# A change to a kernel

A Trainium2 kernel in raw Bass. Each change is traced through the code before it is run; then its result is given, and at the end why.

## The inputs

From the reference program:

~~~python
kernel_name = 'mk_prb_d1_jaxref_r8_69f707'
~~~

The reference program's inputs, by name, type and shape:

~~~text
L0_attn_x: float32 [16, 256, 128]
L0_attn_W: float32 [128, 128]
L0_attn_b: float32 [128]
L0_ffn_gate_w: float32 [8, 128]
L0_ffn_expert_bias: float32 [8]
L0_ffn_w_up: float32 [8, 176, 128]
L0_ffn_w_down: float32 [8, 128, 176]
L0_ffn_shared_w_up: float32 [176, 128]
L0_ffn_shared_w_down: float32 [128, 176]
~~~

## The kernel

This version passes the check below.

~~~python
from contextlib import ExitStack
import concourse.bass as bass
from concourse import mybir
ALU = mybir.AluOpType
ACT = mybir.ActivationFunctionType
F32 = mybir.dt.float32
BF16 = mybir.dt.bfloat16
I32 = mybir.dt.int32
U32 = mybir.dt.uint32
P = 128
D = 128
S = 256
E = 8
HID = 176
TAIL = HID - P
NH = E * HID
KT = NH // P
Q = 2
TILES = 4
CH = TILES * P
LN_EPS = 1e-5
ATT_EPS = 1e-7
W_AT, GATE_AT, B_AT, EB_AT, EARLY = 0, D, D + 32, D + 33, D + 33 + E
SUP_AT, SDOWN_AT, STAIL_AT, LATE = 0, 192, 192 + D, 192 + D + 2 * D
def moe_attention_kernel(nc, x, early, late, up, down, out):
    NCH = x.shape[0]
    with ExitStack() as ctx:
        def sb(name, shape, dt=F32):
            return ctx.enter_context(nc.sbuf_tensor(name, shape, dt))
        def ps(name, shape, dt=F32):
            return ctx.enter_context(nc.psum_tensor(name, shape, dt))
        def sem(name):
            return ctx.enter_context(nc.semaphore(name))
        early_sb = sb("early_sb", [P, EARLY])
        late_sb = sb("late_sb", [P, LATE])
        up_raw = sb("up_raw", [P, NH])
        down_raw = sb("down_raw", [P, KT, D])
        upT = sb("upT", [P, NH], BF16)
        downT = sb("downT", [P, KT, D], BF16)
        W_sb = early_sb[:, W_AT:W_AT + D]
        gateT = early_sb[:, GATE_AT:GATE_AT + 32]
        b_sb = early_sb[:, B_AT:B_AT + 1]
        ebias = early_sb[:, EB_AT:EB_AT + E]
        supT = late_sb[:, SUP_AT:SUP_AT + 192]
        sdown_main = late_sb[:, SDOWN_AT:SDOWN_AT + D]
        sdown_tail = late_sb[:, STAIL_AT:STAIL_AT + 2 * D]
        ident = sb("ident", [P, P])
        dist_i = sb("dist_i", [P, 3 * P], I32)
        dist = sb("dist", [P, 3 * P])
        inv_dist = sb("inv_dist", [P, 3 * P])
        decay = sb("decay", [P, 4 * P])
        iota_i = sb("iota_i", [P, E], I32)
        iota_e = sb("iota_e", [P, E])
        minus_half = sb("minus_half", [P, TILES])
        x_sb = sb("x_sb", [P, NCH, TILES, D])
        stats = sb("stats", [P, TILES, 6])
        meanvar = sb("meanvar", [P, 2, TILES, 2])
        var_eps = sb("var_eps", [P, TILES])
        rstd = sb("rstd", [P, 2, TILES])
        xn = sb("xn", [P, NCH, TILES, D + 2])
        xnT = sb("xnT", [P, 4, CH])
        xnTb = sb("xnTb", [P, 4, CH], BF16)
        projT = sb("projT", [P, 2, CH])
        weighted = sb("weighted", [P, 2, Q, 2 * S])
        probs = sb("probs", [P, 2, Q, 2 * S])
        rowsum = sb("rowsum", [P, Q, 2])
        rownorm = sb("rownorm", [P, Q, 2])
        resid = sb("resid", [P, 2, TILES, D])
        final = sb("final", [P, NCH, TILES, D])
        expneg = sb("expneg", [P, P])
        onep = sb("onep", [P, TILES, E])
        scores = sb("scores", [P, TILES, E])
        biased = sb("biased", [P, TILES, E])
        top8 = sb("top8", [P, TILES, E])
        top8_at = sb("top8_at", [P, TILES, E], U32)
        match = sb("match", [P, 2, TILES, E])
        chosen = sb("chosen", [P, TILES, E])
        gates = sb("gates", [P, 2, TILES, E])
        gated = sb("gated", [P, TILES, NH], BF16)
        hidden = sb("hidden", [P, TILES, NH], BF16)
        hiddenT = sb("hiddenT", [P, 2, TILES, KT, P], BF16)
        srelu = sb("srelu", [P, 2, CH + S])
        shidden = sb("shidden", [P, 2, CH + S])
        h_ps = ps("h_ps", [P, 3 * CH])
        dots_ps = [ps(f"dots{q}", [P, CH]) for q in range(Q)]
        small = ps("small", [P, CH])
        side = ps("side", [P, CH])
        out_ps = ps("out_ps", [P, CH])
        x_loaded = [sem(f"x_loaded{c}") for c in range(NCH)]
        early_loaded, late_loaded = sem("early_loaded"), sem("late_loaded")
        up_loaded, down_loaded = sem("up_loaded"), sem("down_loaded")
        up_cast, down_cast = sem("up_cast"), sem("down_cast")
        ident_step, ident_made = sem("ident_step"), sem("ident_made")
        iotas_made, ones_set, halves_set = sem("iotas_made"), sem("ones_set"), sem("halves_set")
        iota_e_made, decay_step, inverse_made, decay_made = (
            sem("iota_e_made"), sem("decay_step"), sem("inverse_made"), sem("decay_made"))
        stats_step, stats_ready, rstd_step, rstd_ready, xn_ready = (
            sem("stats_step"), sem("stats_ready"), sem("rstd_step"), sem("rstd_ready"), sem("xn_ready"))
        xT_made, xT_taken, xTb_ready = sem("xT_made"), sem("xT_taken"), sem("xTb_ready")
        logits_made, logits_taken = sem("logits_made"), sem("logits_taken")
        expT_made, expT_taken = sem("expT_made"), sem("expT_taken")
        proj_made, proj_taken = sem("proj_made"), sem("proj_taken")
        dots_made, dots_taken = sem("dots_made"), sem("dots_taken")
        tanh_done, exp_done, masked = sem("tanh_done"), sem("exp_done"), sem("masked")
        attn_made, attn_step, attn_taken = sem("attn_made"), sem("attn_step"), sem("attn_taken")
        topk_step, gates_ready = sem("topk_step"), sem("gates_ready")
        h_made, h_taken, squared = sem("h_made"), sem("h_taken"), sem("squared")
        hT_loaded = [[sem(f"hT_loaded{par}{t}") for t in range(TILES)] for par in range(2)]
        sup_made, sup_taken, sup_squared = sem("sup_made"), sem("sup_taken"), sem("sup_squared")
        out_made, final_ready, stored = sem("out_made"), sem("final_ready"), sem("stored")
        def wait(engine, s, value):
            if value > 0:
                engine.wait_ge(s, value)
        def hT_count(c):
            return 16 * (c // 2 + 1)
        block = ctx.enter_context(nc.Block())
        @block.sync
        def _(sp):
            def load_x(c):
                sp.dma_start(x_sb[:, c, :, :].rearrange("p t d -> p (t d)"), x[c, :, :]).then_inc(x_loaded[c], 16)
            def turn(c, t):
                sp.wait_ge(squared, TILES * c + t + 1)
                wait(sp, out_made, TILES * (c - 2) + t + 1)
                sp.dma_start_transpose(hiddenT[:, c % 2, t, :, :], hidden[:, t, :]).then_inc(hT_loaded[c % 2][t], 16)
            def store(c):
                sp.wait_ge(final_ready, c + 1)
                sp.dma_start(out[c, :, :], final[:, c, :, :].rearrange("p t d -> p (t d)")).then_inc(stored, 16)
            load_x(0)
            load_x(1)
            sp.dma_start(late_sb[:, :], late).then_inc(late_loaded, 16)
            for c in range(2, NCH):
                load_x(c)
            for k in range(1, NCH + 2):
                if k - 1 < NCH:
                    turn(k - 1, 0)
                    turn(k - 1, 1)
                    turn(k - 1, 2)
                if k >= 2:
                    store(k - 2)
                if k - 1 < NCH:
                    turn(k - 1, 3)
            sp.wait_ge(stored, 16 * NCH)
        @block.gpsimd
        def _(pool):
            g = nc.gpsimd
            g.memset(minus_half[:, :], -0.5).then_inc(halves_set, 1)
            g.memset(ident[:, :], 0.0).then_inc(ident_step, 1)
            pool.wait_ge(ident_step, 1)
            g.affine_select(out=ident[:, :], in_=ident[:, :], compare_op=ALU.not_equal, fill=1.0, base=0,
                            pattern=[[-1, P]], channel_multiplier=1).then_inc(ident_made, 1)
            g.iota(dist_i[:, 0:2 * P], pattern=[[1, 2 * P]], base=0, channel_multiplier=-1).then_inc(iotas_made, 1)
            g.iota(dist_i[:, 2 * P:3 * P], pattern=[[1, P]], base=-P, channel_multiplier=-1).then_inc(iotas_made, 1)
            g.iota(iota_i[:, :], pattern=[[1, E]], base=0, channel_multiplier=0).then_inc(iotas_made, 1)
            def rsqrt(c):
                wait(pool, rstd_ready, c)
                pool.wait_ge(stats_ready, c + 1)
                g.tensor_scalar(var_eps[:, :], meanvar[:, c % 2, :, 1], LN_EPS, None, ALU.add).then_inc(rstd_step, 1)
                pool.wait_ge(rstd_step, c + 1)
                if c == 0:
                    pool.wait_ge(halves_set, 1)
                wait(pool, xn_ready, TILES * (c - 1))
                g.tensor_tensor(rstd[:, c % 2, :], var_eps[:, :], minus_half[:, :], ALU.pow).then_inc(rstd_ready, 1)
            def finish_decay():
                pool.wait_ge(inverse_made, 1)
                for at in (3, 0):
                    g.affine_select(out=decay[:, at * P:(at + 1) * P], in_=decay[:, 0:P],
                                    compare_op=ALU.not_equal, fill=0.0, base=0, pattern=[[-1, P]],
                                    channel_multiplier=1).then_inc(decay_made, 1)
            def narrow(c):
                pool.wait_ge(xT_taken, c + 1)
                wait(pool, h_made, TILES * (c - 3))
                g.tensor_copy(xnTb[:, c % 4, :], xnT[:, c % 4, :]).then_inc(xTb_ready, 1)
            def mask(c, q):
                pool.wait_ge(exp_done, Q * c + q + 1)
                own = probs[:, c % 2, q, :].rearrange("p (n s) -> p n s", s=P)[:, 0:4:3, :]
                g.affine_select(out=own, in_=own, compare_op=ALU.not_equal, fill=0.0, base=0,
                                pattern=[[0, 2], [-1, P]], channel_multiplier=1).then_inc(masked, 1)
            def square_shared(c, part):
                pool.wait_ge(sup_taken, 2 * c + part + 1)
                wait(pool, out_made, TILES * (c - 1))
                cols = slice(0, CH) if part == 0 else slice(CH, CH + S)
                g.tensor_tensor(shidden[:, c % 2, cols], srelu[:, c % 2, cols], srelu[:, c % 2, cols], ALU.mult
                                ).then_inc(sup_squared, 1)
            def cast_down():
                pool.wait_ge(down_loaded, 16)
                g.tensor_copy(downT[:, :, :], down_raw[:, :, :]).then_inc(down_cast, 1)
            rsqrt(0)
            g.memset(xn[:, :, :, D:D + 2], 1.0).then_inc(ones_set, 1)
            for k in range(0, NCH + 1):
                if k + 1 < NCH:
                    rsqrt(k + 1)
                if k == 0:
                    finish_decay()
                if k < NCH:
                    narrow(k)
                if k >= 1:
                    square_shared(k - 1, 0)
                    square_shared(k - 1, 1)
                if k < NCH:
                    mask(k, 0)
                    mask(k, 1)
                if k == 0:
                    cast_down()
        @block.scalar
        def _(act):
            a = nc.scalar
            act.dma_start(early_sb[:, :], early).then_inc(early_loaded, 16)
            act.dma_start(up_raw[:, :], up).then_inc(up_loaded, 16)
            act.dma_start(down_raw[:, :, :].rearrange("p k d -> p (k d)"), down).then_inc(down_loaded, 16)
            def cast_up():
                act.wait_ge(up_loaded, 16)
                a.activation(upT[:, :], up_raw[:, :], ACT.Copy).then_inc(up_cast, 1)
            def take_xT(c):
                act.wait_ge(xT_made, c + 1)
                wait(act, sup_made, 2 * (c - 3))
                wait(act, dots_made, Q * (c - 3))
                wait(act, xTb_ready, c - 3)
                a.activation(xnT[:, c % 4, :], small[:, :], ACT.Copy).then_inc(xT_taken, 1)
            def exp_logits(c):
                act.wait_ge(logits_made, c + 1)
                wait(act, expT_made, c)
                a.activation(expneg[:, :], small[:, 0:P], ACT.Exp, scale=-1.0).then_inc(logits_taken, 1)
            def take_proj(c):
                act.wait_ge(proj_made, c + 1)
                wait(act, dots_made, Q * (c - 1))
                a.activation(projT[:, c % 2, :], small[:, :], ACT.Identity, bias=b_sb).then_inc(proj_taken, 1)
            def take_tanh(c, q):
                act.wait_ge(dots_taken, Q * c + q + 1)
                a.activation(weighted[:, c % 2, q, :], weighted[:, c % 2, q, :], ACT.Tanh).then_inc(tanh_done, 1)
            def take_exp(c, q):
                act.wait_ge(tanh_done, Q * c + q + 1)
                wait(act, attn_made, Q * (c - 2) + q + 1)
                a.activation(probs[:, c % 2, q, :], weighted[:, c % 2, q, :], ACT.Exp).then_inc(exp_done, 1)
            def relu_shared(c, part):
                act.wait_ge(sup_made, 2 * c + part + 1)
                wait(act, sup_squared, 2 * (c - 1))
                n = CH if part == 0 else S
                a.activation(srelu[:, c % 2, part * CH:part * CH + n], side[:, 0:n], ACT.Relu).then_inc(sup_taken, 1)
            def square(c, t):
                act.wait_ge(h_taken, TILES * c + t + 1)
                if c >= 1:
                    act.wait_ge(hT_loaded[(c - 1) % 2][t], hT_count(c - 1))
                a.activation(hidden[:, t, :], gated[:, t, :], ACT.Square).then_inc(squared, 1)
            for k in range(0, NCH + 1):
                f, c = k, k - 1
                if c >= 0:
                    square(c, 0)
                if f < NCH:
                    take_xT(f)
                    exp_logits(f)
                if k == 0:
                    cast_up()
                if c >= 0:
                    square(c, 1)
                if f < NCH:
                    if f == 0:
                        act.wait_ge(early_loaded, 16)
                    take_proj(f)
                if c >= 0:
                    relu_shared(c, 0)
                    square(c, 2)
                    relu_shared(c, 1)
                if f < NCH:
                    take_tanh(f, 0)
                    take_exp(f, 0)
                if c >= 0:
                    square(c, 3)
                if f < NCH:
                    take_tanh(f, 1)
                    take_exp(f, 1)
        @block.vector
        def _(dve):
            v = nc.vector
            def decay_distance():
                dve.wait_ge(iotas_made, 2)
                v.scalar_tensor_tensor(out=dist[:, :], in0=dist_i[:, :], scalar=-1.0, in1=dist_i[:, :],
                                       op0=ALU.mult, op1=ALU.max).then_inc(decay_step, 1)
                dve.wait_ge(iotas_made, 3)
                v.tensor_copy(iota_e[:, :], iota_i[:, :]).then_inc(iota_e_made, 1)
                dve.wait_ge(decay_step, 1)
                v.tensor_scalar(inv_dist[:, :], dist[:, :], ATT_EPS, None, ALU.add).then_inc(decay_step, 1)
            def decay_inverse():
                dve.wait_ge(decay_step, 2)
                v.reciprocal(decay[:, 0:3 * P], inv_dist[:, :]).then_inc(inverse_made, 1)
            def norm_stats(c):
                dve.wait_ge(x_loaded[c], 16)
                for t in range(TILES):
                    v.bn_stats(stats[:, t, :], x_sb[:, c, t, :]).then_inc(stats_step, 1)
                dve.wait_ge(stats_step, TILES * (c + 1))
                for t in range(TILES):
                    last = v.bn_aggr(meanvar[:, c % 2, t, :], stats[:, t, :])
                last.then_inc(stats_ready, 1)
            def normalize(c):
                dve.wait_ge(rstd_ready, c + 1)
                dve.wait_ge(stats_ready, c + 1)
                for t in range(TILES):
                    v.tensor_scalar(xn[:, c, t, 0:D], x_sb[:, c, t, :], meanvar[:, c % 2, t, 0:1],
                                    rstd[:, c % 2, t:t + 1], ALU.subtract, ALU.mult).then_inc(xn_ready, 1)
            K = 13
            def then(c, k):
                dve.wait_ge(topk_step, K * c + k)
            def route_scores(c):
                dve.wait_ge(expT_made, c + 1)
                v.tensor_scalar(onep[:, :, :], small[:, 0:P].rearrange("p (t e) -> p t e", t=TILES)[:, :, 0:E],
                                1.0, None, ALU.add).then_inc(expT_taken, 1)
                dve.wait_ge(expT_taken, c + 1)
                v.reciprocal(scores[:, :, :], onep[:, :, :]).then_inc(topk_step, 1)
                if c == 0:
                    dve.wait_ge(early_loaded, 16)
                then(c, 1)
                bias = ebias.rearrange("p (a e) -> p a e", a=1).to_broadcast([P, TILES, E])
                v.tensor_tensor(biased[:, :, :], scores[:, :, :], bias, ALU.add).then_inc(topk_step, 1)
            def route_top(c):
                then(c, 2)
                for t in range(TILES):
                    v.max(top8[:, t, :], biased[:, t, :]).then_inc(topk_step, 1)
                then(c, 6)
                for t in range(TILES):
                    v.max_index(top8_at[:, t, :], top8[:, t, :], biased[:, t, :]).then_inc(topk_step, 1)
            def route_match(c):
                if c == 0:
                    dve.wait_ge(iota_e_made, 1)
                then(c, 10)
                for j in range(2):
                    experts = iota_e[:, :].rearrange("p (a e) -> p a e", a=1).to_broadcast([P, TILES, E])
                    v.tensor_tensor(match[:, j, :, :], experts,
                                    top8_at[:, :, j:j + 1].to_broadcast([P, TILES, E]),
                                    ALU.is_equal).then_inc(topk_step, 1)
            def route_gates(c):
                then(c, 12)
                v.tensor_tensor(chosen[:, :, :], match[:, 0, :, :], match[:, 1, :, :], ALU.add).then_inc(topk_step, 1)
                then(c, 13)
                wait(dve, h_taken, TILES * (c - 1))
                v.tensor_tensor(gates[:, c % 2, :, :], chosen[:, :, :], scores[:, :, :], ALU.mult
                                ).then_inc(gates_ready, 1)
            def weigh(c, q):
                if c == 0 and q == 0:
                    dve.wait_ge(decay_made, 2)
                dve.wait_ge(dots_made, Q * c + q + 1)
                wait(dve, exp_done, Q * (c - 2) + q + 1)
                v.tensor_tensor(weighted[:, c % 2, q, :], dots_ps[q][:, :], decay[:, :], ALU.mult
                                ).then_inc(dots_taken, 1)
            def gate(c, t):
                dve.wait_ge(h_made, TILES * c + t + 1)
                if t == 0:
                    dve.wait_ge(gates_ready, c + 1)
                wait(dve, squared, TILES * (c - 1) + t + 1)
                share = gates[:, c % 2, t, :].rearrange("p (e a) -> p e a", a=1).to_broadcast([P, E, HID])
                v.scalar_tensor_tensor(out=gated[:, t, :].rearrange("p (e h) -> p e h", e=E),
                                       in0=h_ps[:, 0:NH].rearrange("p (e h) -> p e h", e=E), scalar=0.0, in1=share,
                                       op0=ALU.max, op1=ALU.mult).then_inc(h_taken, 1)
            def attend(c, q):
                dve.wait_ge(attn_made, Q * c + q + 1)
                sums = side[:, 0:2 * (D + 1)].rearrange("p (t n) -> p t n", t=2)[:, :, D]
                v.tensor_scalar(rowsum[:, q, :], sums, ATT_EPS, None, ALU.add).then_inc(attn_step, 1)
                dve.wait_ge(attn_step, 2 * (Q * c + q) + 1)
                v.reciprocal(rownorm[:, q, :], rowsum[:, q, :]).then_inc(attn_step, 1)
                dve.wait_ge(attn_step, 2 * (Q * c + q) + 2)
                for t in range(2):
                    last = v.scalar_tensor_tensor(
                        out=resid[:, c % 2, 2 * q + t, :], in0=side[:, t * (D + 1):t * (D + 1) + D],
                        scalar=rownorm[:, q, t:t + 1], in1=x_sb[:, c, 2 * q + t, :],
                        op0=ALU.mult, op1=ALU.add)
                last.then_inc(attn_taken, 1)
            def finish(c):
                dve.wait_ge(out_made, TILES * (c + 1))
                dve.wait_ge(attn_taken, Q * (c + 1))
                v.tensor_tensor(final[:, c, :, :].rearrange("p t d -> p (t d)"), out_ps[:, :],
                                resid[:, c % 2, :, :].rearrange("p t d -> p (t d)"), ALU.add
                                ).then_inc(final_ready, 1)
            norm_stats(0)
            normalize(0)
            decay_distance()
            decay_inverse()
            for k in range(0, NCH + 2):
                g, f, c, o = k + 1, k, k - 1, k - 2
                mid = 0 <= c < NCH
                if g < NCH:
                    norm_stats(g)
                if mid:
                    gate(c, 0)
                    attend(c, 0)
                if g < NCH:
                    normalize(g)
                if mid:
                    gate(c, 1)
                    attend(c, 1)
                if f < NCH:
                    route_scores(f)
                    route_top(f)
                if mid:
                    gate(c, 2)
                if f < NCH:
                    route_match(f)
                    weigh(f, 0)
                    route_gates(f)
                if mid:
                    gate(c, 3)
                if f < NCH:
                    weigh(f, 1)
                if o >= 0:
                    finish(o)
        @block.tensor
        def _(pe):
            t_ = nc.tensor
            def transpose_x(c):
                if c == 0:
                    pe.wait_ge(ident_made, 1)
                wait(pe, proj_taken, c)
                for t in range(TILES):
                    pe.wait_ge(xn_ready, TILES * c + t + 1)
                    last = t_.transpose(small[:, t * P:(t + 1) * P], xn[:, c, t, 0:D], ident[:, :])
                last.then_inc(xT_made, 1)
            def logits(c):
                if c == 0:
                    pe.wait_ge(early_loaded, 16)
                pe.wait_ge(xT_taken, c + 1)
                for t in range(TILES):
                    last = t_.matmul(small[32 * t:32 * t + 32, 0:P], gateT, xnT[:, c % 4, t * P:(t + 1) * P],
                                     start=True, stop=True)
                last.then_inc(logits_made, 1)
            def transpose_exp(c):
                pe.wait_ge(logits_taken, c + 1)
                t_.transpose(small[:, 0:P], expneg[:, :], ident[:, :]).then_inc(expT_made, 1)
            def project(c):
                pe.wait_ge(expT_taken, c + 1)
                t_.matmul(small[:, :], W_sb, xnT[:, c % 4, :], start=True, stop=True).then_inc(proj_made, 1)
            def dots(c, q):
                pe.wait_ge(proj_taken, c + 1)
                wait(pe, dots_taken, Q * (c - 1) + q + 1)
                for k in range(2):
                    at = q * S + k * P
                    last = t_.matmul(dots_ps[q][:, k * S:(k + 1) * S], xnT[:, c % 4, at:at + P],
                                     projT[:, c % 2, q * S:(q + 1) * S], start=True, stop=True)
                last.then_inc(dots_made, 1)
            def attend(c, q):
                pe.wait_ge(masked, Q * c + q + 1)
                if c == 0 and q == 0:
                    pe.wait_ge(ones_set, 1)
                if q == 0:
                    wait(pe, sup_taken, 2 * c)
                else:
                    pe.wait_ge(attn_taken, Q * c + 1)
                for t in range(2):
                    for k in range(2):
                        last = t_.matmul(side[:, t * (D + 1):(t + 1) * (D + 1)],
                                         probs[:, c % 2, q, k * S + t * P:k * S + (t + 1) * P],
                                         xn[:, c, 2 * q + k, 0:D + 1], start=(k == 0), stop=(k == 1))
                last.then_inc(attn_made, 1)
            def shared_main(c):
                if c == 0:
                    pe.wait_ge(late_loaded, 16)
                pe.wait_ge(attn_taken, Q * (c + 1))
                t_.matmul(side[:, :], supT[:, 0:P], xnT[:, c % 4, :], start=True, stop=True).then_inc(sup_made, 1)
            def shared_tail(c):
                pe.wait_ge(sup_taken, 2 * c + 1)
                for h in range(2):
                    last = t_.matmul(side[64 * h:64 * h + 64, 0:S], supT[:, P:P + 64],
                                     xnT[:, c % 4, h * S:(h + 1) * S], start=True, stop=True)
                last.then_inc(sup_made, 1)
            def up_tile(c, t):
                if c == 0 and t == 0:
                    pe.wait_ge(up_cast, 1)
                if t == 0:
                    pe.wait_ge(xTb_ready, c + 1)
                wait(pe, h_taken, TILES * c + t)
                for at in range(0, NH, CH):
                    to = min(at + CH, NH)
                    last = t_.matmul(h_ps[:, at:to], xnTb[:, c % 4, t * P:(t + 1) * P], upT[:, at:to],
                                     start=True, stop=True)
                last.then_inc(h_made, 1)
            def shared_down(c):
                pe.wait_ge(sup_squared, 2 * (c + 1))
                wait(pe, final_ready, c)
                pairs = out_ps[:, :].rearrange("p (h t d) -> p h t d", h=2, t=2)
                for i in range(2):
                    at = CH + i * P
                    t_.matmul(pairs[:, :, i, :], shidden[:, c % 2, at:at + P], sdown_tail, start=(i == 0), stop=False,
                              skip_group_check=True)
                for t in range(TILES):
                    t_.matmul(out_ps[:, t * P:(t + 1) * P], shidden[:, c % 2, t * P:(t + 1) * P], sdown_main,
                              start=False, stop=False, skip_group_check=True)
            def down_tile(c, t):
                if c == 0 and t == 0:
                    pe.wait_ge(down_cast, 1)
                pe.wait_ge(hT_loaded[c % 2][t], hT_count(c))
                for j in range(KT):
                    last = t_.matmul(out_ps[:, t * P:(t + 1) * P], hiddenT[:, c % 2, t, j, :], downT[:, j, :],
                                     start=False, stop=(j == KT - 1), skip_group_check=True)
                last.then_inc(out_made, 1)
            for k in range(0, NCH + 2):
                f, c, o = k, k - 1, k - 2
                front, mid, back = f < NCH, 0 <= c < NCH, o >= 0
                if mid:
                    up_tile(c, 0)
                    attend(c, 0)
                if front:
                    transpose_x(f)
                if back:
                    shared_down(o)
                if mid:
                    up_tile(c, 1)
                if front:
                    logits(f)
                if mid:
                    attend(c, 1)
                if back:
                    down_tile(o, 0)
                if front:
                    transpose_exp(f)
                if mid:
                    up_tile(c, 2)
                if back:
                    down_tile(o, 1)
                if front:
                    project(f)
                if mid:
                    shared_main(c)
                if back:
                    down_tile(o, 2)
                if front:
                    dots(f, 0)
                if mid:
                    up_tile(c, 3)
                    shared_tail(c)
                if front:
                    dots(f, 1)
                if back:
                    down_tile(o, 3)
def kernel(**inputs):
    import numpy as _np
    import concourse.bacc as _bacc
    from concourse import mybir as _mybir
    from concourse.bass_utils import run_bass_kernel_spmd as _run
    get = {n: _np.asarray(a) for n, a in inputs.items()}
    f32 = _np.float32
    x = get["L0_attn_x"]
    NB = x.shape[0]
    NCH = NB // Q
    x_in = x.reshape(NCH, Q, 2, P, D).transpose(0, 3, 1, 2, 4).reshape(NCH, P, TILES * D)
    early = _np.zeros((P, EARLY), f32)
    early[:, W_AT:W_AT + D] = get["L0_attn_W"]
    early[:, GATE_AT:GATE_AT + E] = get["L0_ffn_gate_w"].T
    early[:, B_AT] = get["L0_attn_b"]
    early[:, EB_AT:EB_AT + E] = get["L0_ffn_expert_bias"][None, :]
    late = _np.zeros((P, LATE), f32)
    late[:, SUP_AT:SUP_AT + HID] = get["L0_ffn_shared_w_up"].T
    sdown = get["L0_ffn_shared_w_down"].T
    late[:, SDOWN_AT:SDOWN_AT + D] = sdown[0:P]
    late[0:TAIL, STAIL_AT:STAIL_AT + D] = sdown[P:HID]
    late[64:64 + TAIL, STAIL_AT + D:STAIL_AT + 2 * D] = sdown[P:HID]
    up = get["L0_ffn_w_up"].reshape(NH, D).T
    down = get["L0_ffn_w_down"].transpose(0, 2, 1).reshape(KT, P, D).transpose(1, 0, 2).reshape(P, KT * D)
    nc = _bacc.Bacc("TRN2", target_bir_lowering=False, num_devices=1)
    arrays, args = {}, []
    for name, a in (("x", x_in), ("early", early), ("late", late), ("up", up), ("down", down)):
        a = _np.ascontiguousarray(a)
        arrays[f"in_{name}"] = a
        args.append(nc.dram_tensor(f"in_{name}", a.shape, _mybir.dt.from_np(a.dtype), kind="ExternalInput").ap())
    args.append(nc.dram_tensor("out_y", (NCH, P, TILES * D), _mybir.dt.float32, kind="ExternalOutput").ap())
    moe_attention_kernel(nc, *args)
    r = _run(nc, [arrays], core_ids=[0])
    y = r.results[0]["out_y"].reshape(NCH, P, Q, 2, D).transpose(0, 2, 3, 1, 4)
    return _np.ascontiguousarray(y.reshape(NB, S, D))
~~~

## The check

Each version is built for the chip and then run in the instruction-level simulator with its race detector on. The run must end, and the outputs must be finite and agree with the reference within bounds. A version can fail by a data race, a semaphore race, a deadlock, NaN or inf, wrong values, a read of memory that it has not written, or a refusal by the build. The simulator fills memory that was never written with NaN and refuses most reads of bytes that still belong to an earlier tile. The race detector takes semaphore waits and drains, with what follows from them, as order. Queue order serves between TensorE's matmuls and transposes, except in the row-tile case below; on another engine it does not order a compute instruction's write after an earlier compute instruction's read, whatever the distance. It also counts as data races, when nothing orders them, two engines on one PSUM bank and 32-partition quadrant, reads included; two matmuls from different row tiles of one tiling mode into one bank and quadrant; and two Pool instructions in which different Q7 cores both read or both write the same 16 partitions, the cores being counted from each operand's start partition. A wait on an engine's compute instruction covers its earlier compute instructions. Most reads of SBUF or PSUM bytes last written under another tensor's name are refused, padding included.

## Change 1, to the kernel above

~~~diff
--- before.py
+++ after.py
@@ -45,6 +45,7 @@
         sdown_main = late_sb[:, SDOWN_AT:SDOWN_AT + D]
         sdown_tail = late_sb[:, STAIL_AT:STAIL_AT + 2 * D]
         ident = sb("ident", [P, P])
+        ident_b = sb("ident_b", [P, P], BF16)
         dist_i = sb("dist_i", [P, 3 * P], I32)
         dist = sb("dist", [P, 3 * P])
         inv_dist = sb("inv_dist", [P, 3 * P])
@@ -77,12 +78,12 @@
         chosen = sb("chosen", [P, TILES, E])
         gates = sb("gates", [P, 2, TILES, E])
         gated = sb("gated", [P, TILES, NH], BF16)
-        hidden = sb("hidden", [P, TILES, NH], BF16)
         hiddenT = sb("hiddenT", [P, 2, TILES, KT, P], BF16)
         srelu = sb("srelu", [P, 2, CH + S])
         shidden = sb("shidden", [P, 2, CH + S])
         h_ps = ps("h_ps", [P, 3 * CH])
-        dots_ps = [ps(f"dots{q}", [P, CH]) for q in range(Q)]
+        dots_ps = ps("dots", [P, CH])
+        turn_ps = ps("turn", [P, CH])
         small = ps("small", [P, CH])
         side = ps("side", [P, CH])
         out_ps = ps("out_ps", [P, CH])
@@ -90,7 +91,7 @@
         early_loaded, late_loaded = sem("early_loaded"), sem("late_loaded")
         up_loaded, down_loaded = sem("up_loaded"), sem("down_loaded")
         up_cast, down_cast = sem("up_cast"), sem("down_cast")
-        ident_step, ident_made = sem("ident_step"), sem("ident_made")
+        ident_step, ident_made, identb_made = sem("ident_step"), sem("ident_made"), sem("identb_made")
         iotas_made, ones_set, halves_set = sem("iotas_made"), sem("ones_set"), sem("halves_set")
         iota_e_made, decay_step, inverse_made, decay_made = (
             sem("iota_e_made"), sem("decay_step"), sem("inverse_made"), sem("decay_made"))
@@ -105,23 +106,18 @@
         attn_made, attn_step, attn_taken = sem("attn_made"), sem("attn_step"), sem("attn_taken")
         topk_step, gates_ready = sem("topk_step"), sem("gates_ready")
         h_made, h_taken, squared = sem("h_made"), sem("h_taken"), sem("squared")
-        hT_loaded = [[sem(f"hT_loaded{par}{t}") for t in range(TILES)] for par in range(2)]
+        turned = sem("turned")
         sup_made, sup_taken, sup_squared = sem("sup_made"), sem("sup_taken"), sem("sup_squared")
         out_made, final_ready, stored = sem("out_made"), sem("final_ready"), sem("stored")
         def wait(engine, s, value):
             if value > 0:
                 engine.wait_ge(s, value)
-        def hT_count(c):
-            return 16 * (c // 2 + 1)
+        HALVES = [(0, 8), (8, KT)]
         block = ctx.enter_context(nc.Block())
         @block.sync
         def _(sp):
             def load_x(c):
                 sp.dma_start(x_sb[:, c, :, :].rearrange("p t d -> p (t d)"), x[c, :, :]).then_inc(x_loaded[c], 16)
-            def turn(c, t):
-                sp.wait_ge(squared, TILES * c + t + 1)
-                wait(sp, out_made, TILES * (c - 2) + t + 1)
-                sp.dma_start_transpose(hiddenT[:, c % 2, t, :, :], hidden[:, t, :]).then_inc(hT_loaded[c % 2][t], 16)
             def store(c):
                 sp.wait_ge(final_ready, c + 1)
                 sp.dma_start(out[c, :, :], final[:, c, :, :].rearrange("p t d -> p (t d)")).then_inc(stored, 16)
@@ -131,14 +127,8 @@
             for c in range(2, NCH):
                 load_x(c)
             for k in range(1, NCH + 2):
-                if k - 1 < NCH:
-                    turn(k - 1, 0)
-                    turn(k - 1, 1)
-                    turn(k - 1, 2)
                 if k >= 2:
                     store(k - 2)
-                if k - 1 < NCH:
-                    turn(k - 1, 3)
             sp.wait_ge(stored, 16 * NCH)
         @block.gpsimd
         def _(pool):
@@ -236,35 +226,41 @@
                 wait(act, sup_squared, 2 * (c - 1))
                 n = CH if part == 0 else S
                 a.activation(srelu[:, c % 2, part * CH:part * CH + n], side[:, 0:n], ACT.Relu).then_inc(sup_taken, 1)
-            def square(c, t):
-                act.wait_ge(h_taken, TILES * c + t + 1)
-                if c >= 1:
-                    act.wait_ge(hT_loaded[(c - 1) % 2][t], hT_count(c - 1))
-                a.activation(hidden[:, t, :], gated[:, t, :], ACT.Square).then_inc(squared, 1)
+            def square(c, t, half):
+                act.wait_ge(turned, 2 * (TILES * c + t) + half + 1)
+                wait(act, out_made, TILES * (c - 2) + t + 1)
+                at, to = HALVES[half]
+                src = turn_ps[:, :].bitcast(BF16)[:, 0:(to - at) * P]
+                a.activation(hiddenT[:, c % 2, t, at:to, :].rearrange("p k n -> p (k n)"), src, ACT.Square
+                             ).then_inc(squared, 1)
             for k in range(0, NCH + 1):
                 f, c = k, k - 1
                 if c >= 0:
-                    square(c, 0)
+                    square(c, 0, 0)
+                    square(c, 0, 1)
                 if f < NCH:
                     take_xT(f)
                     exp_logits(f)
                 if k == 0:
                     cast_up()
                 if c >= 0:
-                    square(c, 1)
+                    square(c, 1, 0)
+                    square(c, 1, 1)
                 if f < NCH:
                     if f == 0:
                         act.wait_ge(early_loaded, 16)
                     take_proj(f)
                 if c >= 0:
                     relu_shared(c, 0)
-                    square(c, 2)
+                    square(c, 2, 0)
+                    square(c, 2, 1)
                     relu_shared(c, 1)
                 if f < NCH:
                     take_tanh(f, 0)
                     take_exp(f, 0)
                 if c >= 0:
-                    square(c, 3)
+                    square(c, 3, 0)
+                    square(c, 3, 1)
                 if f < NCH:
                     take_tanh(f, 1)
                     take_exp(f, 1)
@@ -338,13 +334,13 @@
                     dve.wait_ge(decay_made, 2)
                 dve.wait_ge(dots_made, Q * c + q + 1)
                 wait(dve, exp_done, Q * (c - 2) + q + 1)
-                v.tensor_tensor(weighted[:, c % 2, q, :], dots_ps[q][:, :], decay[:, :], ALU.mult
+                v.tensor_tensor(weighted[:, c % 2, q, :], dots_ps[:, :], decay[:, :], ALU.mult
                                 ).then_inc(dots_taken, 1)
             def gate(c, t):
                 dve.wait_ge(h_made, TILES * c + t + 1)
                 if t == 0:
                     dve.wait_ge(gates_ready, c + 1)
-                wait(dve, squared, TILES * (c - 1) + t + 1)
+                wait(dve, turned, 2 * (TILES * (c - 1) + t) + 2)
                 share = gates[:, c % 2, t, :].rearrange("p (e a) -> p e a", a=1).to_broadcast([P, E, HID])
                 v.scalar_tensor_tensor(out=gated[:, t, :].rearrange("p (e h) -> p e h", e=E),
                                        in0=h_ps[:, 0:NH].rearrange("p (e h) -> p e h", e=E), scalar=0.0, in1=share,
@@ -368,6 +364,8 @@
                 v.tensor_tensor(final[:, c, :, :].rearrange("p t d -> p (t d)"), out_ps[:, :],
                                 resid[:, c % 2, :, :].rearrange("p t d -> p (t d)"), ALU.add
                                 ).then_inc(final_ready, 1)
+            dve.wait_ge(ident_made, 1)
+            v.tensor_copy(ident_b[:, :], ident[:, :]).then_inc(identb_made, 1)
             norm_stats(0)
             normalize(0)
             decay_distance()
@@ -427,10 +425,10 @@
                 t_.matmul(small[:, :], W_sb, xnT[:, c % 4, :], start=True, stop=True).then_inc(proj_made, 1)
             def dots(c, q):
                 pe.wait_ge(proj_taken, c + 1)
-                wait(pe, dots_taken, Q * (c - 1) + q + 1)
+                wait(pe, dots_taken, Q * c + q)
                 for k in range(2):
                     at = q * S + k * P
-                    last = t_.matmul(dots_ps[q][:, k * S:(k + 1) * S], xnT[:, c % 4, at:at + P],
+                    last = t_.matmul(dots_ps[:, k * S:(k + 1) * S], xnT[:, c % 4, at:at + P],
                                      projT[:, c % 2, q * S:(q + 1) * S], start=True, stop=True)
                 last.then_inc(dots_made, 1)
             def attend(c, q):
@@ -480,10 +478,21 @@
                 for t in range(TILES):
                     t_.matmul(out_ps[:, t * P:(t + 1) * P], shidden[:, c % 2, t * P:(t + 1) * P], sdown_main,
                               start=False, stop=False, skip_group_check=True)
+            def turn(c, t, half):
+                if c == 0 and t == 0 and half == 0:
+                    pe.wait_ge(identb_made, 1)
+                pe.wait_ge(h_taken, TILES * c + t + 1)
+                wait(pe, squared, 2 * (TILES * c + t) + half)
+                at, to = HALVES[half]
+                dst = turn_ps[:, :].bitcast(BF16)
+                for j in range(at, to):
+                    last = t_.transpose(dst[:, (j - at) * P:(j - at + 1) * P], gated[:, t, j * P:(j + 1) * P],
+                                        ident_b[:, :])
+                last.then_inc(turned, 1)
             def down_tile(c, t):
                 if c == 0 and t == 0:
                     pe.wait_ge(down_cast, 1)
-                pe.wait_ge(hT_loaded[c % 2][t], hT_count(c))
+                pe.wait_ge(squared, 2 * (TILES * c + t + 1))
                 for j in range(KT):
                     last = t_.matmul(out_ps[:, t * P:(t + 1) * P], hiddenT[:, c % 2, t, j, :], downT[:, j, :],
                                      start=False, stop=(j == KT - 1), skip_group_check=True)
@@ -499,34 +508,45 @@
                 if back:
                     shared_down(o)
                 if mid:
+                    turn(c, 0, 0)
                     up_tile(c, 1)
                 if front:
                     logits(f)
                 if mid:
                     attend(c, 1)
+                    turn(c, 0, 1)
                 if back:
                     down_tile(o, 0)
                 if front:
                     transpose_exp(f)
                 if mid:
+                    turn(c, 1, 0)
                     up_tile(c, 2)
                 if back:
                     down_tile(o, 1)
+                if mid:
+                    turn(c, 1, 1)
                 if front:
                     project(f)
                 if mid:
                     shared_main(c)
+                    turn(c, 2, 0)
+                    up_tile(c, 3)
                 if back:
                     down_tile(o, 2)
                 if front:
                     dots(f, 0)
                 if mid:
-                    up_tile(c, 3)
+                    turn(c, 2, 1)
                     shared_tail(c)
+                if back:
+                    down_tile(o, 3)
+                if mid:
+                    turn(c, 3, 0)
                 if front:
                     dots(f, 1)
-                if back:
-                    down_tile(o, 3)
+                if mid:
+                    turn(c, 3, 1)
 def kernel(**inputs):
     import numpy as _np
     import concourse.bacc as _bacc
~~~

### Trace

1. Hunks in order.
   - `ident_b` [P, P] BF16 is added in SBUF.
   - `hidden` is removed. The two `dots` banks become one `dots_ps` and one `turn_ps`.
   - Semaphore `identb_made` is added. `hT_loaded` gives way to `turned`, `hT_count` to `HALVES = [(0, 8), (8, KT)]`.
   - SP loses `turn`; only loads and stores stay.
   - ACT: `square(c, t, half)` reads `turn_ps` as BF16 and writes `hiddenT`. Two calls stand in each old slot.
   - DVE: `weigh` reads the single `dots_ps`, `gate` waits on `turned`, and a prologue copy makes `ident_b`.
   - PE: `dots` waits `Q * c + q`, `turn` is new, `down_tile` waits on `squared`. The loop places eight `turn` calls per chunk and moves `up_tile(c, 3)` and `down_tile(o, 3)`.

2. Space and shapes. HID = 176, E = 8, so NH = 1408 and KT = 11. PSUM holds `h_ps` 3 banks, then dots, turn, small, side and out at 1 each: 8 banks, as before. SBUF loses 4*1408*2 = 11264 bytes per partition and gains 256. `turn_ps` as BF16 has 1024 columns. Half 0 takes 8*128 = 1024 of them, half 1 takes 3*128 = 384, so both fit one 2 KiB bank.

3. Are the new operands legal, and is the layout right? `t_.transpose` takes BF16 `gated` and BF16 `ident_b`, with BF16 output in PSUM; the Trainium skill says transposes write the input dtype uncast. It also says 1- or 2-byte outputs are written two at a time as one word. Here the runs are 128 elements, unit step, starting at multiples of 256 bytes, so each element lands at its own address. ACT reads BF16 from PSUM at aligned addresses and writes SBUF, which that engine may do. Slice `j` of `hiddenT` becomes hidden-by-token, as `matmul(..., hiddenT[:, c % 2, t, j, :], downT[:, j, :])` needs. Squaring after the transpose gives the same values as before it.

4. Who writes `ident_b` before its first read? DVE waits `ident_made >= 1`, copies, and increments `identb_made`; `turn(0, 0, 0)` waits for that. Pool makes `ident` at its start with no wait on DVE, so the new prologue wait is met.

5. The shared dots bank. Could `dots(c, 1)` write while `weigh(c, 0)` reads? `wait(pe, dots_taken, Q * c + q)` asks 2c+1 for q = 1, met only after `weigh(c, 0)`. For q = 0 it asks 2c, so after `weigh(c-1, 1)`. At k = 0: `dots(0, 0)`, then `weigh(0, 0)` on DVE, which needs `decay_made >= 2` and `dots_made >= 1`, then `dots(0, 1)` with `dots_taken` 1. Nothing DVE does before `weigh(0, 0)` depends on `dots(0, 1)`. Closed.

6. Reuse of `turn_ps`, `gated` and `hiddenT`. `turn(c, t, half)` waits `squared >= 2*(4c+t)+half`, so every earlier square has read the bank. `square` waits `turned` one higher, so the bank never has PE and ACT on it at once. `gate(c, t)` waits `turned >= 2*(4(c-1)+t)+2`, so both halves have read the old `gated` tile. `square` waits `out_made >= 4(c-2)+t+1` before overwriting the same parity of `hiddenT`. `down_tile(o, t)` waits `squared >= 2(4o+t+1)`, which covers both halves. Only ACT increments `squared` and only PE increments `turned`. No race shows here.

7. Now the orders of the two queues, since `square` needs PE and PE needs ACT. How large is NCH? SP calls `load_x(1)` unconditionally, which reads `x_loaded[1]`, so NCH is at least 2, and at k = 1 both `front` (f = 1) and `mid` (c = 0) hold.

8. k = 0 first. ACT runs `take_xT(0)` (`xT_taken` = 1), `exp_logits(0)`, `cast_up`, `take_proj(0)`, and the tanh and exp pairs. PE runs `transpose_x(0)`, `logits(0)`, `transpose_exp(0)`, `project(0)`, `dots(0, 0)`, `dots(0, 1)`. No turn or square is present. The iteration completes.

9. k = 1, PE in program order: `up_tile(0, 0)`, `attend(0, 0)`, `transpose_x(1)`, `turn(0, 0, 0)`, `up_tile(0, 1)`, `logits(1)`, `attend(0, 1)`, `turn(0, 0, 1)`. DVE's `gate(0, 0)` gives `h_taken` = 1, so `turn(0, 0, 0)` runs and leaves `turned` = 1. `up_tile(0, 1)` follows with `h_taken >= 1`. Then `logits(1)` has `pe.wait_ge(xT_taken, c + 1)`, that is `xT_taken >= 2`.

10. k = 1, ACT in program order: `square(0, 0, 0)`, `square(0, 0, 1)`, `take_xT(1)`. The first waits `turned >= 1`, is met, and makes `squared` = 1. The second waits `turned >= 2*(0)+1+1 = 2`. Which instruction brings `turned` to 2? Only `turn(0, 0, 1)`, and on PE that stands behind `logits(1)`. `logits(1)` waits for `xT_taken` = 2, which only `take_xT(1)` gives, and on ACT that stands behind `square(0, 0, 1)`.

11. Can anything step out of this ring? The Trainium skill gives ACT as strict FIFO. For TensorE it allows only weight loads to be pulled ahead, and matmuls start in program order. The waits are explicit `wait_ge` calls in each engine's own stream, so neither engine passes its wait. No other line increments `turned` or `xT_taken`. The cycle holds on every schedule: ACT at `turned >= 2`, PE at `xT_taken >= 2`. In the old code `square(c, 0)` needed only `h_taken`, which PE did not hold behind `logits`.

12. The rest of the machine then stops too. DVE reaches `attend(0, 1)`, needing `attn_made >= 2` from PE behind `logits(1)`. Pool waits at `narrow(1)` for `xT_taken >= 2`, or earlier. SP waits for `final_ready >= 1`.

13. The later places, briefly. `square(c, 1, 1)` stands before `take_proj(f)` on ACT, and `turn(c, 1, 1)` before `project(f)` on PE; that order agrees. `square(c, 2, 1)` precedes `relu_shared(c, 1)`, and `turn(c, 2, 1)` precedes `shared_tail(c)`; this agrees too. `take_exp(f, 0)` precedes `square(c, 3, 0)`, and its `dots(f, 0)` is earlier on PE. Only the first tile's second half is crossed with ACT's order.

14. Weighing. Operand legality, space, values and buffer reuse close. Up to k = 1 no unordered pair appears. The crossed order of `logits(1)`/`turn(0, 0, 1)` on PE against `square(0, 0, 1)`/`take_xT(1)` on ACT is certain and arrives in the second trip. The forecast is a hang with no output produced.

Verdict before the run: it deadlocks (chance of passing: 2 in 100).

### Result

The version deadlocked.

~~~text
DeadlockException: Deadlock detected!
simulate(): machine quiescent with 40 timeline(s) still parked — deadlock:
  core 0 I-118: parked on SemWait { wait: SyncWait { sync_type: semaphore, id: 130, ant_name: Some("xT_taken"), wait_mode: sem_ge_imm, wait_value: Some(2), wait_reg: None }, receive_overhead_ns: 35 }
  core 0 I-1290: parked on SemWait { wait: SyncWait { sync_type: semaphore, id: 130, ant_name: Some("xT_taken"), wait_mode: sem_ge_imm, wait_value: Some(2), wait_reg: None }, receive_overhead_ns: 29 }
  core 0 I-262: parked on SemWait { wait: SyncWait { sync_type: semaphore, id: 151, ant_name: Some("turned"), wait_mode: sem_ge_imm, wait_value: Some(2), wait_reg: None }, receive_overhead_ns: 8 }
[cut]
~~~

## Trying a fix

Steps 9 to 11 found this fault. The line `turned` >= 2 fits `square(0, 0, 1)`; the two lines `xT_taken` >= 2, I-118 and I-1290, fit `logits(1)` and likely `narrow(1)`. A repair must put `turn(c, 0, 1)` before `logits(f)` on PE.

~~~diff
--- before.py
+++ after.py
@@ -511,9 +511,9 @@
                     turn(c, 0, 0)
                     up_tile(c, 1)
+                    turn(c, 0, 1)
                 if front:
                     logits(f)
                 if mid:
                     attend(c, 1)
-                    turn(c, 0, 1)
                 if back:
                     down_tile(o, 0)
~~~

`turn(0, 0, 1)` now needs only `h_taken` >= 1 and `squared` >= 1, both reachable before `logits(1)`, so `square(0, 0, 1)` and then `take_xT(1)` can run. Each later `turn` pair agrees with ACT's order, and the `out_made` counts belong to earlier trips. Semaphore counts, space and buffers are unchanged. What remains is a fault after the hang's point, such as a race or the BF16 transposes in `turn_ps`; the waits recounted show none, so a pass is likely. Chance of passing: 87 in 100.

The patched version passed the check.

The run confirms the cure: the crossed order is gone and no second fault showed in the simulator; the patched version was not run on a chip. "A repair must put" is too strong: moving `square(c, 0, 1)` behind `exp_logits(f)` on ACT would also break the ring. The patch gives up issuing `logits(f)` and `attend(c, 1)` between the first tile's two turns.

## Why change 1 failed

Every wait must be met by work that does not itself depend on that wait being passed. ACT is strict FIFO, and TensorE only pulls weight loads ahead (the Trainium skill, TensorE page). In the first kernel `square(0, 0)` waited on `h_taken` alone, and `gate(0, 0)` needs nothing behind `logits(1)`. A chip with these same queues would hang as well; not run.

The trace in hindsight. Steps 9 and 10 decided it, with step 11 closing the escape; the run of the change and the pass of the patched version bear them out.

One clause of step 11 is too wide: the old `square(c, 0)` needed only `h_taken` at c = 0, and from c = 1 it also waited on `hT_loaded`. The deadlock falls at c = 0, so the verdict does not rest on it.

The sums in step 2 hold: 4*1408*2 = 11264, 128*2 = 256, 8*128 = 1024, 3*128 = 384. The remaining orders in step 13 and the reuse waits in steps 5 and 6 also stand in the patched version, whose pass settles them for the simulator only.

To carry over. When a transfer done by another queue is replaced by work on PE that ACT must consume, list both queues' instructions for one trip side by side. Check that no wait on either queue needs an instruction of the other that stands behind a wait for something later on the first, whether directly or through a third engine.
